# A change to a kernel

A Trainium2 kernel in Tile. Each change is traced through the code before it is run; then its result is given, and at the end why.

## The inputs

The reference program's inputs, by name, type and shape:

~~~text
x: float32 [6250, 256]
src: int32 [200000]
dst: int32 [200000]
L0_gnn_W: float32 [256, 256]
L0_gnn_b: float32 [256]
L0_mix_Wqkv: float32 [768, 256]
L0_mix_ln1_g: float32 [256]
L0_mix_ln1_b: float32 [256]
L0_mix_W1: float32 [256, 256]
L0_mix_b1: float32 [256]
L0_mix_W2: float32 [256, 256]
L0_mix_b2: float32 [256]
L0_mix_ln2_g: float32 [256]
L0_mix_ln2_b: float32 [256]
L0_ffn_gate_w: float32 [256, 8]
L0_ffn_gate_b: float32 [8]
L0_ffn_w1: float32 [8, 256, 1024]
L0_ffn_b1: float32 [8, 1024]
L0_ffn_w2: float32 [8, 1024, 256]
L0_ffn_b2: float32 [8, 256]
~~~

## The kernel

This version passes the check below. Parts that the changes do not touch are left out, as marked.

~~~python
from contextlib import ExitStack
import concourse.bass as bass
import concourse.tile as tile
from concourse import mybir
from concourse._compat import with_exitstack
F32 = mybir.dt.float32
BF16 = mybir.dt.bfloat16
I32 = mybir.dt.int32
U16 = mybir.dt.uint16
AF = mybir.ActivationFunctionType
OP = mybir.AluOpType
AX = mybir.AxisListType
PSUM = bass.MemoryType.PSUM
DRAM = bass.MemoryType.DRAM
P = 128
N_NODES = 6250
N_EDGES = 200000
D = 256
NB = 49
TAIL = N_NODES - (NB - 1) * P
NT = (N_EDGES + P - 1) // P
LAST = N_EDGES - (NT - 1) * P
NC = (NT + P - 1) // P
SE = 64
LP, LR = 125, 25
LN = 8
SN, ST = 112, 7
SW = 384
TRASH = 6400
AGR = TRASH + P
ND = (NB + 1) // 2
NDC = ND // 5
GN = 6
NG = 22
HID = NB * GN // 2
NGB = NB // 2
EB = 34
NGT = NGB * EB
NGC = (NGT + P - 1) // P
# ... lines 40 to 45 stand in the diff
CAP = 977
SLOTS = N_EXP * CAP
NCT = (CAP + P - 1) // P
EPS = 1e-5
FAR = 1.0e6
@with_exitstack
def graph_block_kernel(
    ctx: ExitStack,
    tc: tile.TileContext,
    x, src, dst, gnn_w, gnn_b, wqkv_t, ln1_g, ln1_b, w1_t, b1_c, w2_t, b2, ln2_g, ln2_b,
    gate_w, gate_b, fw1, fb1_c, fw2, fb2, out,
):
    nc = tc.nc
    V = nc.vector
    def rows(t):
        return P if t < NB - 1 else TAIL
    def node_rows(ap, t0, n):
        r = rows(t0)
        return ap[t0 * P:t0 * P + n * r, :].rearrange("(t p) d -> p t d", p=r)
    fours = [(t, 4) for t in range(0, NB - 1, 4)] + [(NB - 1, 1)]
    twos = [(t, 2) for t in range(0, NB - 1, 2)] + [(NB - 1, 1)]
    const = ctx.enter_context(tc.tile_pool(name="const", bufs=1))
    keep = ctx.enter_context(tc.tile_pool(name="keep", bufs=1))
    dram = ctx.enter_context(tc.tile_pool(name="dram", bufs=1, space=DRAM))
    def iota(pool, shape, name, pattern, base=0, mult=0, dtype=F32):
        o = pool.tile(shape, dtype, name=name)
        nc.gpsimd.iota(o, pattern=pattern, base=base, channel_multiplier=mult,
                       allow_small_or_imprecise_dtypes=True)
        return o
    g_dram = dram.tile([N_NODES, 3 * D], BF16, name="g_dram")
    agg = dram.tile([AGR, D], F32, name="agg")
    deg_dram = dram.tile([AGR, 1], F32, name="deg_dram")
    q_dram = dram.tile([len(twos), P, 2, 2 * P], F32, name="q_dram")
    xbuf = dram.tile([SLOTS, ROW], F32, name="xbuf")
    main = ExitStack()
    lists = main.enter_context(tc.tile_pool(name="lists", bufs=1))
    idx = lists.tile([P, NGC * P], I32, name="idx")
    rel = lists.tile([P, NGC * P], F32, name="rel")
    hiT = lists.tile([P, NDC, 2, 5 * NG], F32, name="hiT")
    loT = lists.tile([P, NDC, 2, 5 * NG], F32, name="loT")
    big = main.enter_context(tc.tile_pool(name="big", bufs=1))
    xs3 = big.tile([P, NB, 3 * D], BF16, name="xs3")
    xv = xs3.bitcast(F32)
    wpool = main.enter_context(tc.tile_pool(name="wts", bufs=1))
    mx = main.enter_context(tc.tile_pool(name="mx", bufs=1))
    mps = main.enter_context(tc.tile_pool(name="mmps", bufs=3, space=PSUM))
    early = ExitStack()
    raw = early.enter_context(tc.tile_pool(name="raw", bufs=1, side="right"))
    rwx = ExitStack()
    rw = rwx.enter_context(tc.tile_pool(name="raww", bufs=2, side="right"))
    rps = early.enter_context(tc.tile_pool(name="rawps", bufs=1, space=PSUM))
    kps = early.enter_context(tc.tile_pool(name="kvps", bufs=1, space=PSUM))
    LE = LR * SE
# ... lines 99 to 111 stand in the diff
    V.tensor_scalar(ident, jp, 0.0, None, op0=OP.is_equal)
    identb = const.tile([P, P], BF16, name="identb")
    V.tensor_copy(identb, ident)
    upto = const.tile([P, P], F32, name="upto")
    V.tensor_scalar(upto, jp, 0.0, None, op0=OP.is_ge)
    ones = const.tile([P, P], F32, name="ones")
    V.memset(ones, 1.0)
    pid = iota(const, [P, NB], "pid", [[P, NB]], mult=1)
    valid = const.tile([P, NB], F32, name="valid")
    V.tensor_scalar(valid, pid, float(N_NODES) - 0.5, None, op0=OP.is_lt)
    iota8 = iota(const, [P, N_EXP], "iota8", [[1, N_EXP]])
    iota8p = const.tile([P, N_EXP], F32, name="iota8p")
    V.tensor_scalar(iota8p, iota8, float(N_EXP), None, op0=OP.add)
    rowb = iota(const, [P, P], "rowb", [[1, P]], dtype=BF16)
    hib = iota(const, [P, NB * GN], "hib", [[1, NB * GN]], base=-HID, dtype=BF16)
    nz = SLOTS // P
    blank = raw.tile([P, nz, 2], F32, name="blank")
    V.memset(blank[:, :, 0:1], 0.0)
    V.memset(blank[:, :, 1:2].bitcast(I32), int(FAR))
    zeros = raw.tile([P, D], F32, name="zeros")
    V.memset(zeros, 0.0)
    mv = keep.tile([P, NB, 2], F32, name="mv")
    rstd = keep.tile([P, NB], F32, name="rstd")
    nmr = keep.tile([P, NB], F32, name="nmr")
    dinv = keep.tile([P, NB], F32, name="dinv")
    kvb = keep.tile([P, 2, 132], F32, name="kvb")
    base = keep.tile([P, N_EXP], F32, name="base")
    V.memset(base, 0.0)
    mstat = keep.tile([P, 6, 2], F32, name="mstat")
    V.memset(mstat, 1.0)
    def rsqrt(pool, o, v, add, name, bufs=1):
        r, w = v.shape
        def t(k):
            return pool.tile([P, w], F32, name=f"rs_{k}{name}", tag=f"rs_{k}{name}", bufs=bufs)[:r]
        h, s, y = t("h"), t("s"), t("y")
        V.tensor_scalar(h, v, add, -0.5, op0=OP.add, op1=OP.mult)
        V.tensor_scalar(y.bitcast(I32), h.bitcast(I32), -0.5, float(0x5F3759DF - 2 ** 22 - 2 ** 30),
                        op0=OP.mult, op1=OP.add)
        for k in range(3):
            V.tensor_mul(s, y, y)
            V.tensor_mul(s, s, h)
            V.scalar_tensor_tensor(o if k == 2 else y, s, 1.5, y, op0=OP.add, op1=OP.mult)
    def bank():
        return mps.tile([P, 512], F32, name="mm", tag="mm")
    def pair(tag, bufs, name):
        return mx.tile([P, 2, D], F32, name=name, tag=tag, bufs=bufs)
    def turn(s, r, n):
        tp = bank().rearrange("p (c m) -> p c m", c=2)
        for c in range(2):
# ... lines 161 to 205 stand in the diff
    V.tensor_scalar(p16, p16i, float(LN), None, op0=OP.mult)
    off16 = iota(raw, [P, P], "off16", [[1, P]])
    V.tensor_scalar(off16, off16, p16, None, op0=OP.subtract)
    grp = iota(raw, [P, ST], "grp", [[-16, ST]], mult=1)
# ... lines 210 to 326 stand in the diff
    V.tensor_scalar(selg, pg, pid[:, 0:1], None, op0=OP.is_equal)
    sel5 = raw.tile([P, 5, 5, NG], F32, name="sel5")
    V.memset(sel5, 0.0)
    for b in range(5):
        V.tensor_copy(sel5[:, b, b, :], selg)
    W = 5 * NG
# ... lines 333 to 388 stand in the diff
    gate_s = load_w(gate_w, N_EXP, "gate_s")
    b1_s = wpool.tile([P, 2], F32, name="b1_s")
    nc.sync.dma_start(b1_s, b1_c)
    g1_c = columns(ln1_g, "g1_c")
    be1_c = columns(ln1_b, "be1_c")
    gnn_b_s = spread(gnn_b, wpool, "gnn_b_s")
    ln1_g_s = spread(ln1_g, wpool, "ln1_g_s")
    lb_s = spread(ln1_b, wpool, "lb_s")
# ... lines 397 to 491 stand in the diff
        with tc.tile_pool(name="gp", bufs=1, side="right") as gp:
            def gbank(name, w=P):
                return rps.tile([P, 512], F32, name=name, tag="et_ps", bufs=2)[:, :w]
            di = gp.tile([P, NC, P], I32, name="di")
            si = gp.tile([P, NC, P], I32, name="si")
            nc.gpsimd.iota(di[:, NC - 1, :], pattern=[[1, P]], base=TRASH, channel_multiplier=0)
            V.memset(si[:, NC - 1, :], 0)
            for d, ap in ((di, dst), (si, src)):
                end = (NC - 1) * P * P
                nc.sync.dma_start(d[:, :NC - 1, :], ap[:end].rearrange("(c p e) -> p c e", p=P, e=P))
                w = (N_EDGES - end) // P
                nc.sync.dma_start(d[:w, NC - 1, :], ap[end:end + w * P].rearrange("(p e) -> p e", e=P))
                nc.sync.dma_start(d[w:w + 1, NC - 1, :LAST], ap[end + w * P:].rearrange("(p e) -> p e", p=1))
            nc.sync.dma_start(agg[N_NODES:N_NODES + 2 * P, :].rearrange("(t p) d -> p t d", p=P),
                              zeros.unsqueeze(1).to_broadcast([P, 2, D]))
            nc.sync.dma_start(agg[N_NODES + 2 * P:AGR, :], zeros[:AGR - N_NODES - 2 * P, :])
            trash = gp.tile([P, 1], F32, name="trash")
            V.tensor_scalar(trash, pid[:, 0:1], float(TRASH), None, op0=OP.add)
            dc = gp.tile([P, P], F32, name="dc")
            sc = gp.tile([P, P], I32, name="sc")
            def turned(c):
                for s, o in ((di, dc), (si, sc)):
                    cf = gp.tile([P, P], F32, name="cf", tag="dg")
                    V.tensor_copy(cf, s[:, c, :])
                    ct_ps = gbank("ct_ps")
                    nc.tensor.transpose(ct_ps, cf, ident)
                    V.tensor_copy(o, ct_ps)
            def merged(i):
# ... lines 520 to 528 left out
                V.scalar_tensor_tensor(fore, jp, 0.0, eq, op0=OP.is_lt, op1=OP.mult)
                rep = gp.tile([P, 1], F32, name="rep", tag="rep")
                V.tensor_reduce(rep, fore, AX.X, OP.add)
                V.tensor_scalar(rep, rep, 0.0, None, op0=OP.is_equal)
                to = gp.tile([P, 1], F32, name="to", tag="to")
                V.tensor_scalar(to, cur, trash, rep, op0=OP.subtract, op1=OP.mult)
                V.tensor_scalar(to, to, trash, None, op0=OP.add)
                toi = gp.tile([P, 1], I32, name="toi", tag="toi")
# ... lines 537 to 539 left out
            for c in range(NC):
                turned(c)
                with tc.For_i(0, P, 1) as i:
                    eq, toi = merged(i)
                    ct = gp.tile([P, 1], F32, name="ct", tag="ct")
                    V.tensor_reduce(ct, eq, AX.X, OP.add)
                    nc.gpsimd.indirect_dma_start(
                        out=deg_dram, out_offset=bass.IndirectOffsetOnAxis(ap=toi, axis=0),
                        in_=ct, in_offset=None, compute_op=OP.add)
# ... lines 549 to 555 stand in the diff
                    eq, toi = merged(i)
                    gi = gp.tile([P, 1], I32, name="gi", tag="gi")
                    V.tensor_copy(gi, sc[:, bass.ds(i, 1)])
                    g3 = gp.tile([P, 3 * D], BF16, name="g3", tag="g3")
                    nc.gpsimd.indirect_dma_start(
                        out=g3, out_offset=None, in_=g_dram,
                        in_offset=bass.IndirectOffsetOnAxis(ap=gi, axis=0))
# ... lines 563 to 566 left out
                        nc.tensor.matmul(sp_, eb, g3[:, h * D:(h + 1) * D], start=(h == 0), stop=(h == 2))
                    sm = gp.tile([P, D], F32, name="smg", tag="smg")
                    V.tensor_copy(sm, sp_)
                    nc.gpsimd.indirect_dma_start(
                        out=agg, out_offset=bass.IndirectOffsetOnAxis(ap=toi, axis=0),
                        in_=sm, in_offset=None, compute_op=OP.add)
            for t0, n in fours:
# ... lines 574 to 580 stand in the diff
    with tc.tile_pool(name="ga", bufs=GB, side="right") as ga, \
            tc.tile_pool(name="de", bufs=2, side="right") as de, \
            tc.tile_pool(name="gaps", bufs=2, space=PSUM) as gps, \
            tc.tile_pool(name="deps", bufs=1, space=PSUM) as dps, \
            tc.tile_pool(name="bups", bufs=2, space=PSUM) as bps, \
            tc.manual_schedule():
        sums = {}
        there = set()
        scatters = []
        def put_sum(t, ps):
            gi = t // 2
            if gi not in sums:
                sums[gi] = pair("G", 3, "ag")
            nc.scalar.copy(sums[gi][:, t % 2, :], ps)
# ... lines 595 to 607 left out
        def dense():
# ... lines 609 to 611 left out
            for u in range(ND + 1):
                for p in range(half):
# ... lines 614 to 626 left out
                    if made is not None:
                        uu, pp, oh = made
                        for i in range(2):
                            g = 2 * pp + i
                            w = GN if g < NG - 2 else 4
                            at = GN * g if g < NG - 1 else P - 4
# ... lines 633 to 671 left out
        def small(shape, name, bufs=2, dtype=F32):
# ... lines 673 to 744 left out
            def load(gi):
                if gi < NGR:
                    t0, n = twos[gi]
                    r = rows(t0)
                    xts[gi] = pair("X", 4, "xt")
                    nc.sync.dma_start(xts[gi][:r, :n, :], node_rows(x, t0, n))
                    qs[gi] = pair("Q", 2, "q")
                    nc.sync.dma_start(qs[gi][:, :, :n * r], q_dram[gi, :, :, :n * r])
# ... lines 753 to 816 left out
                    slot = slots[c] = mx.tile([P, 2, ROW], F32, name="slot", tag="slot", bufs=3)
# ... lines 818 to 912 left out
        G, Dn, S = gather(), dense(), rounds()
# ... lines 914 to 1033 left out
~~~

## The check

Each version is built for the chip and then run in the instruction-level simulator with its race detector on. The run must end, and the outputs must be finite and agree with the reference within bounds. A version can fail by a data race, a semaphore race, a deadlock, NaN or inf, wrong values, a read of memory that it has not written, or a refusal by the build. The simulator fills memory that was never written with NaN and refuses most reads of bytes that still belong to an earlier tile. Tile gives a tile its slot at its first write; tiles of one tag take their slots in the order in which the code first writes them, while other ready work may be reordered; a deadlock over slots is found when the kernel is built.

## Change 1, to the kernel above

~~~diff
--- before.py
+++ after.py
@@ -40,6 +40,8 @@
 GB = 11
 LAG = 8
 SIDE = 0.56
+NX = 6
+FIRST = 1.2
 ROW = 2 * D + 2
 N_EXP = 8
 DFF = 1024
@@ -99,13 +101,21 @@
     dl = raw.tile([LP, LE], I32, name="dl")
     for p0, p1 in ((0, 32), (32, 64), (64, 96), (96, LP)):
         nc.sync.dma_start(dl[p0:p1], dst[p0 * LE:p1 * LE].rearrange("(p e) -> p e", e=LE))
+    V.memset(xv[:, NB - 1, :], 0.0)
+    def load_w(ap, o, name, pool=wpool):
+        w = pool.tile([P, 2, o], F32, name=name)
+        nc.sync.dma_start(w, ap.rearrange("(c p) o -> p c o", p=P))
+        return w
+    def load_x(t0, n):
+        nc.sync.dma_start(xv[:rows(t0), t0:t0 + n, :D], node_rows(x, t0, n))
+    for f in fours[:2]:
+        load_x(*f)
+    wqkv_s = load_w(wqkv_t, 3 * D, "wqkv_s", raw)
+    for f in fours[2:]:
+        load_x(*f)
     nx = raw.tile([LP, 1], I32, name="nx")
     V.memset(nx, 9999)
     nc.sync.dma_start(nx[:LP - 1], dst[LE:].rearrange("(p e) -> p e", e=LE)[:, 0:1])
-    V.memset(xv[:, NB - 1, :], 0.0)
-    for t0, n in fours:
-        r = rows(t0)
-        nc.scalar.dma_start(xv[:r, t0:t0 + n, :D], node_rows(x, t0, n))
     reps = iota(raw, [P, SN * ST], "reps", [[LN, SN * ST]], dtype=mybir.dt.int16)
     jp = iota(const, [P, P], "jp", [[1, P]], mult=-1, dtype=I32)
     ident = const.tile([P, P], F32, name="ident")
@@ -161,45 +171,11 @@
             for i in range(n):
                 nc.tensor.transpose(tp[:, c, i * r:(i + 1) * r], s[:r, i, c * P:(c + 1) * P], ident[:r, :r])
         return tp
-    lastf = raw.tile([LP, LR], F32, name="lastf")
-    V.tensor_copy(lastf, dl[:, SE - 1::SE])
     oneb = raw.tile([P, 1], BF16, name="oneb")
     V.memset(oneb, 1.0)
-    cr_ps = rps.tile([P, 512], F32, name="cr_ps")
-    for g in range(LR):
-        lt = rw.tile([LP, SN * ST], BF16, name="lt", tag="lt", bufs=2)
-        V.tensor_scalar(lt, reps[:LP], lastf[:, g:g + 1], None, op0=OP.is_gt)
-        for k in range(ST):
-            nc.tensor.matmul(cr_ps[:SN, k:k + 1], lt[:, k * SN:(k + 1) * SN], oneb[:LP],
-                             start=(g == 0 and k == 0), stop=(g == LR - 1 and k == ST - 1))
-    at0 = raw.tile([SN, ST], F32, name="at0")
-    V.tensor_scalar(at0, cr_ps[:SN, :ST], float(SE), float(N_EDGES - SW), op0=OP.mult, op1=OP.min)
-    at0i = raw.tile([SN, ST], I32, name="at0i")
-    V.tensor_copy(at0i, at0)
-    one_by_one = (dst.rearrange("(n o) -> n o", o=1), src.rearrange("(n o) -> n o", o=1))
     nodef = iota(raw, [P, LN, ST], "nodef", [[1, LN], [LN * SN, ST]], mult=LN)
     negn = raw.tile([P, LN, ST], F32, name="negn")
     V.tensor_scalar(negn, nodef, -1.0, 0.5, op0=OP.mult, op1=OP.add)
-    cnt = raw.tile([SN, LN, ST], F32, name="cnt")
-    for k in range(ST):
-        er = rw.tile([SN, SW], I32, name="er", tag="er", bufs=3)
-        nc.gpsimd.indirect_dma_start(
-            out=er, out_offset=None, in_=one_by_one[0],
-            in_offset=bass.IndirectOffsetOnAxis(ap=at0i[:, k:k + 1], axis=0))
-        for i in range(LN):
-            if k % 2 == 0:
-                jr = rw.tile([SN, SW], BF16, name="jr", tag="jr", bufs=1)
-                V.tensor_scalar(jr, er, nodef[:SN, i, k:k + 1], None, op0=OP.is_lt, op1=OP.add,
-                                accum_out=cnt[:, i, k:k + 1])
-            else:
-                ja = rw.tile([SN, SW], BF16, name="ja", tag="ja", bufs=1)
-                nc.scalar.activation(ja, er, AF.Sign, bias=negn[:SN, i, k:k + 1],
-                                     accum_out=cnt[:, i, k:k + 1])
-    V.tensor_scalar(cnt[:, :, 1::2], cnt[:, :, 1::2], -0.5, float(SW // 2), op0=OP.mult, op1=OP.add)
-    full = raw.tile([SN, ST], F32, name="full")
-    V.tensor_scalar(full, at0, float(N_EDGES - SW) - 0.5, None, op0=OP.is_lt)
-    V.scalar_tensor_tensor(full, cnt[:, LN - 1, :], float(SW) - 0.5, full, op0=OP.is_ge, op1=OP.mult)
-    V.tensor_tensor(cnt, cnt, at0.unsqueeze(1).to_broadcast([SN, LN, ST]), op=OP.add)
     p16i = iota(raw, [P, 1], "p16i", [[0, 1]], mult=1, dtype=I32)
     V.tensor_scalar(p16i, p16i, 15, None, op0=OP.bitwise_and)
     p16 = raw.tile([P, 1], F32, name="p16")
@@ -210,117 +186,25 @@
     grp2 = raw.tile([P, ST], F32, name="grp2")
     V.tensor_scalar(grp2, grp, 0.0, None, op0=OP.is_ge)
     V.scalar_tensor_tensor(grp, grp, 15.5, grp2, op0=OP.is_lt, op1=OP.mult)
-    mask = raw.tile([SN, LN * ST, ST], F32, name="mask")
-    V.tensor_tensor(mask, cnt.rearrange("p i k -> p (i k)").unsqueeze(2).to_broadcast([SN, LN * ST, ST]),
-                    grp[:SN].unsqueeze(1).to_broadcast([SN, LN * ST, ST]), op=OP.mult)
-    sm_ps = rps.tile([P, 512], F32, name="sm_ps")
-    be_ps = cr_ps[:, 64:64 + NB]
-    for i in range(LN):
-        pick = rw.tile([P, P], F32, name="pick", tag="pick")
-        V.tensor_scalar(pick, off16, float(i), None, op0=OP.is_equal)
-        nc.tensor.matmul(be_ps, pick[:SN], mask[:, i * ST:(i + 1) * ST, :].rearrange("p k c -> p (k c)"),
-                         start=(i == 0), stop=(i == LN - 1))
-    begin = raw.tile([P, NB + 1], F32, name="begin")
-    V.memset(begin[:, NB:], float(N_EDGES))
-    V.tensor_copy(begin[:, :NB], be_ps)
     nxt = raw.tile([P, P], F32, name="nxt")
     V.tensor_scalar(nxt, jp, -1.0, None, op0=OP.is_equal)
     wrap = raw.tile([P, P], F32, name="wrap")
     V.tensor_scalar(wrap, jp, float(P - 1), None, op0=OP.is_equal)
-    nx_ps = sm_ps[:, :NB]
-    nc.tensor.matmul(nx_ps, nxt, begin[:, :NB], start=True, stop=False)
-    nc.tensor.matmul(nx_ps, wrap, begin[:, 1:], start=False, stop=True)
-    deg = raw.tile([P, NB], F32, name="deg")
-    V.tensor_tensor(deg, nx_ps, begin[:, :NB], op=OP.subtract)
-    rsqrt(raw, dinv, deg, 1.0, "d")
-    V.memset(mv, 0.0)
-    for t in range(NB):
-        r = rows(t)
-        six = rw.tile([P, 6], F32, name="six", tag="six", bufs=4)
-        V.bn_stats(six[:r], xv[:r, t, :D])
-        V.bn_aggr(mv[:r, t, :], six[:r])
-    rsqrt(raw, rstd, mv[:, :, 1], EPS, "x")
-    V.scalar_tensor_tensor(nmr, mv[:, :, 0], -1.0, rstd, op0=OP.mult, op1=OP.mult)
-    def four(name):
-        t = mx.tile([P, 2 * ROW], F32, name=name, tag="slot", bufs=3)
-        return t[:, :4 * D].rearrange("p (t d) -> p t d", d=D)
-    def in_parts(t0, n, xs):
-        r = rows(t0)
-        part = [xs3[:r, t0:t0 + n, c * D:(c + 1) * D] for c in range(3)]
-        nc.scalar.copy(part[0], xs[:r, :n, :])
-        rest = four("rest")
-        V.tensor_tensor(rest[:r, :n, :], xs[:r, :n, :], part[0], op=OP.subtract)
-        nc.scalar.copy(part[1], rest[:r, :n, :])
-        V.tensor_tensor(part[2], rest[:r, :n, :], part[1], op=OP.subtract)
-    def graph_rows(load):
-        w = raw.tile([P, NB], F32, name="w", tag="w")
-        V.tensor_mul(w, rstd, dinv)
-        nb = raw.tile([P, NB], F32, name="nb", tag="nb")
-        V.scalar_tensor_tensor(nb, mv[:, :, 0], -1.0, w, op0=OP.mult, op1=OP.mult)
-        for t0, n in fours:
-            r = rows(t0)
-            if load:
-                nc.sync.dma_start(xv[:r, t0:t0 + n, :D], node_rows(x, t0, n))
-            xs = four("xs")
-            for i in range(n):
-                t = t0 + i
-                if i % 2 == 0:
-                    V.tensor_scalar(xs[:r, i, :], xv[:r, t, :D], mv[:r, t, 0:1], w[:r, t:t + 1],
-                                    op0=OP.subtract, op1=OP.mult)
-                else:
-                    nc.scalar.activation(xs[:r, i, :], xv[:r, t, :D], AF.Identity,
-                                         bias=nb[:r, t:t + 1], scale=w[:r, t:t + 1])
-            in_parts(t0, n, xs)
-            nc.sync.dma_start(node_rows(g_dram, t0, n), xs3[:r, t0:t0 + n, :])
-            if load:
-                nc.sync.dma_start(node_rows(agg, t0, n), xs[:r, :n, :])
-    graph_rows(False)
     sel0 = raw.tile([P, P], F32, name="sel0")
     V.tensor_scalar(sel0, ones, pid[:, 0:1], None, op0=OP.mult)
     V.tensor_scalar(sel0, sel0, 0.0, None, op0=OP.is_equal)
-    fb_ps = sm_ps[:, 64:64 + NGB]
-    nc.tensor.matmul(fb_ps, sel0, begin[:, 1:2 * NGB:2], start=True, stop=True)
-    fb = raw.tile([P, NGB], F32, name="fb")
-    V.tensor_copy(fb, fb_ps)
-    fd = raw.tile([P, NGB], F32, name="fd")
-    V.tensor_copy(fd[:, 0:1], fb[:, 0:1])
-    V.tensor_tensor(fd[:, 1:], fb[:, 1:], fb[:, :NGB - 1], op=OP.subtract)
     past = iota(raw, [P, NGC, NGB], "past", [[P, NGC], [-EB, NGB]], mult=1)
     V.tensor_scalar(past, past, 0.0, None, op0=OP.is_ge)
     nth = raw.tile([P, NGC], F32, name="nth")
     V.tensor_reduce(nth, past, AX.X, OP.add)
-    V.tensor_tensor(past, past, fd.unsqueeze(1).to_broadcast([P, NGC, NGB]), op=OP.mult)
-    gst = raw.tile([P, NGC], F32, name="gst")
-    V.tensor_reduce(gst, past, AX.X, OP.add)
     rid = iota(raw, [P, NGC], "rid", [[P, NGC]], mult=1)
     goff = raw.tile([P, NGC], F32, name="goff")
     V.scalar_tensor_tensor(goff, nth, -float(EB), rid, op0=OP.mult, op1=OP.add)
     V.tensor_scalar(goff, goff, float(EB), float(P), op0=OP.add, op1=OP.mult)
-    V.tensor_add(gst, gst, goff)
+    nfirst = raw.tile([P, NGC], F32, name="nfirst")
+    V.tensor_scalar(nfirst, nth, 2.0 * P, -float(P), op0=OP.mult, op1=OP.add)
     gov = raw.tile([P, NGC], F32, name="gov")
     V.tensor_scalar(gov, rid, float(NGT) - 0.5, None, op0=OP.is_lt)
-    V.scalar_tensor_tensor(gov, gst, float(N_EDGES - P) + 0.5, gov, op0=OP.is_gt, op1=OP.mult)
-    gsi = raw.tile([P, NGC], I32, name="gsi")
-    V.tensor_scalar(gsi, gst, float(N_EDGES - P), None, op0=OP.min)
-    nfirst = raw.tile([P, NGC], F32, name="nfirst")
-    V.tensor_scalar(nfirst, nth, 2.0 * P, -float(P), op0=OP.mult, op1=OP.add)
-    for c0 in range(0, NGC, 4):
-        m = min(4, NGC - c0)
-        et = [rps.tile([P, 512], F32, name="et_ps", tag="et_ps", bufs=2) for _ in range(2)]
-        for c in range(c0, c0 + m):
-            for o, a, e, f in zip(("gd", "gs"), one_by_one, et, (nfirst, None)):
-                w = rw.tile([P, P], I32, name=o, tag=o)
-                nc.gpsimd.indirect_dma_start(
-                    out=w, out_offset=None, in_=a,
-                    in_offset=bass.IndirectOffsetOnAxis(ap=gsi[:, c:c + 1], axis=0))
-                wf = w.bitcast(F32)
-                if f is None:
-                    V.tensor_copy(wf, w)
-                else:
-                    V.tensor_scalar(wf, w, f[:, c:c + 1], None, op0=OP.subtract)
-                nc.tensor.transpose(e[:, (c - c0) * P:(c - c0 + 1) * P], wf, ident)
-        for o, e in zip((rel, idx), et):
-            nc.scalar.copy(o[:, c0 * P:(c0 + m) * P], e[:, :m * P])
     pg = iota(raw, [P, NG], "pg", [[GN, NG]])
     V.tensor_scalar(pg[:, NG - 1:], pg[:, NG - 1:], -2.0, None, op0=OP.add)
     selg = raw.tile([P, NG], F32, name="selg")
@@ -333,56 +217,28 @@
     size = raw.tile([P, 1], F32, name="size")
     V.tensor_scalar(size, pid[:, 0:1], float(GN * (NG - 2)) - 0.5, -2.0, op0=OP.is_gt, op1=OP.mult)
     V.tensor_scalar(size, size, float(GN), None, op0=OP.add)
-    picked = []
-    for k, (v, w) in enumerate(((begin, NDC), (pid, NDC), (size, 1))):
-        o = sm_ps[:W, 128 + 16 * k:128 + 16 * k + w]
-        for b in range(5):
-            rhs = v if w == 1 else v[:, 2 * b:NB:10]
-            nc.tensor.matmul(o, sel5[:, b].rearrange("p a g -> p (a g)"), rhs, start=(b == 0), stop=(b == 4))
-        t = raw.tile([P, w], F32, name=f"picked{k}")
-        V.tensor_copy(t[:W], o)
-        picked.append(t)
-    first, node0, gsize = picked
-    ei = raw.tile([P, NDC], I32, name="ei")
-    V.tensor_scalar(ei[:W], first[:W], float(N_EDGES - 2 * P), None, op0=OP.min)
-    vend = raw.tile([P, NDC], F32, name="vend")
-    for c in range(NDC):
-        wd, ws, hs = (rw.tile([P, 2 * P], I32, name=o, tag=o) for o in ("wd", "ws", "hs"))
-        for o, a in zip((wd, ws), one_by_one):
-            nc.gpsimd.indirect_dma_start(
-                out=o[:W], out_offset=None, in_=a,
-                in_offset=bass.IndirectOffsetOnAxis(ap=ei[:W, c:c + 1], axis=0))
-        kf = wd.bitcast(F32)
-        V.tensor_scalar(kf[:W], wd[:W], node0[:W, c:c + 1], None, op0=OP.subtract)
-        vl = rw.tile([P, 2 * P], F32, name="vl", tag="vl")
-        V.tensor_scalar(vl[:W], kf[:W], 0.0, None, op0=OP.is_ge)
-        V.scalar_tensor_tensor(vl[:W], kf[:W], gsize[:W], vl[:W], op0=OP.is_lt, op1=OP.mult)
-        V.tensor_copy(vend[:W, c:c + 1], vl[:W, 2 * P - 1:])
-        V.tensor_scalar(hs[:W], ws[:W], 7, None, op0=OP.arith_shift_right)
-        V.tensor_scalar(ws[:W], ws[:W], P - 1, None, op0=OP.bitwise_and)
-        V.scalar_tensor_tensor(kf[:W], hs[:W], float(GN), kf[:W], op0=OP.mult, op1=OP.add)
-        V.scalar_tensor_tensor(kf[:W], kf[:W], -float(HID + 200), vl[:W], op0=OP.add, op1=OP.mult)
-        V.tensor_scalar(kf[:W], kf[:W], 200.0, None, op0=OP.add)
-        lf = hs.bitcast(F32)
-        V.tensor_copy(lf[:W], ws[:W])
-        for v, o in ((kf, hiT), (lf, loT)):
-            et_ps = rps.tile([P, 512], F32, name="et_ps", tag="et_ps", bufs=2)
-            for h in range(2):
-                nc.tensor.transpose(et_ps[:, h * W:(h + 1) * W], v[:W, h * P:(h + 1) * P], ident[:W, :W])
-            nc.scalar.copy(o[:, c].rearrange("p h g -> p (h g)"), et_ps[:, :2 * W])
-    def load_w(ap, o, name, pool=wpool):
-        w = pool.tile([P, 2, o], F32, name=name)
-        nc.sync.dma_start(w, ap.rearrange("(c p) o -> p c o", p=P))
-        return w
-    def spread(ap, pool, name, n=D, tag=""):
-        w = pool.tile([P, n], F32, name=name, tag=tag or name)
+    hmask = raw.tile([P, 4, 32], F32, name="hmask")
+    nc.gpsimd.iota(hmask, pattern=[[-32, 4], [0, 32]], base=0, channel_multiplier=1,
+                   allow_small_or_imprecise_dtypes=True)
+    hm2 = raw.tile([P, 4, 32], F32, name="hm2")
+    V.tensor_scalar(hm2, hmask, 0.0, None, op0=OP.is_ge)
+    V.scalar_tensor_tensor(hmask, hmask, 31.0, hm2, op0=OP.is_le, op1=OP.mult)
+    vas = []
+    for i in range(2):
+        va = raw.tile([P, 2, 129], F32, name=f"va{i}")
+        V.memset(va[:, :, 128:129], 1.0)
+        vas.append(va)
+    V.memset(mv, 0.0)
+    odd = raw.tile([P, 6], F32, name="odd")
+    V.memset(odd, 0.0)
+    def spread(ap, pool, name, n=D):
+        w = pool.tile([P, n], F32, name=name)
         nc.sync.dma_start(w, bass.AP(tensor=ap.tensor, offset=ap.offset, ap=[[0, P], [1, n]]))
         return w
     def columns(ap, name):
         w = wpool.tile([P, 2], F32, name=name)
         nc.sync.dma_start(w, ap.rearrange("(c p) -> p c", p=P))
         return w
-    wqkv_s = load_w(wqkv_t, 3 * D, "wqkv_s", raw)
     gnn_w_s = load_w(gnn_w, D, "gnn_w_s")
     w1_s = load_w(w1_t, D, "w1_s")
     w2_s = load_w(w2_t, D, "w2_s")
@@ -397,95 +253,356 @@
     ln2_g_s = spread(ln2_g, wpool, "ln2_g_s")
     ln2_b_s = spread(ln2_b, wpool, "ln2_b_s")
     gate_b_s = spread(gate_b, wpool, "gate_b_s", N_EXP)
-    hmask = raw.tile([P, 4, 32], F32, name="hmask")
-    nc.gpsimd.iota(hmask, pattern=[[-32, 4], [0, 32]], base=0, channel_multiplier=1,
-                   allow_small_or_imprecise_dtypes=True)
-    hm2 = raw.tile([P, 4, 32], F32, name="hm2")
-    V.tensor_scalar(hm2, hmask, 0.0, None, op0=OP.is_ge)
-    V.scalar_tensor_tensor(hmask, hmask, 31.0, hm2, op0=OP.is_le, op1=OP.mult)
     b2_s = spread(b2, raw, "b2_s")
-    V.tensor_add(lb_s, lb_s, b2_s)
-    vas = []
-    for i in range(2):
-        va = raw.tile([P, 2, 129], F32, name=f"va{i}")
-        V.memset(va[:, :, 128:129], 1.0)
-        vas.append(va)
     kv_ps = kps.tile([P, 2, 132], F32, name="kv_ps")
+    cr_ps = rps.tile([P, 512], F32, name="cr_ps")
+    sm_ps = rps.tile([P, 512], F32, name="sm_ps")
+    one_by_one = (dst.rearrange("(n o) -> n o", o=1), src.rearrange("(n o) -> n o", o=1))
+    begin = raw.tile([P, NB + 1], F32, name="begin")
+    V.memset(begin[:, NB:], float(N_EDGES))
+    def x_stats(t0, t1):
+        for t in range(t0, t1):
+            r = rows(t)
+            six = rw.tile([P, 6], F32, name="six", tag="six", bufs=4)
+            V.bn_stats(six[:r], xv[:r, t, :D])
+            V.bn_aggr(mv[:r, t, :], six[:r])
+            yield
+        rsqrt(raw, rstd[:, t0:t1], mv[:, t0:t1, 1], EPS, f"x{t1 - t0}")
+        V.scalar_tensor_tensor(nmr[:, t0:t1], mv[:, t0:t1, 0], -1.0, rstd[:, t0:t1], op0=OP.mult, op1=OP.mult)
+        yield
+    def four(name):
+        t = mx.tile([P, 2 * ROW], F32, name=name, tag="slot", bufs=3)
+        return t[:, :4 * D].rearrange("p (t d) -> p t d", d=D)
+    def in_parts(t0, n, xs):
+        r = rows(t0)
+        part = [xs3[:r, t0:t0 + n, c * D:(c + 1) * D] for c in range(3)]
+        nc.scalar.copy(part[0], xs[:r, :n, :])
+        yield
+        rest = four("rest")
+        V.tensor_tensor(rest[:r, :n, :], xs[:r, :n, :], part[0], op=OP.subtract)
+        yield
+        nc.scalar.copy(part[1], rest[:r, :n, :])
+        yield
+        V.tensor_tensor(part[2], rest[:r, :n, :], part[1], op=OP.subtract)
+    def row_weights():
+        w = raw.tile([P, NB], F32, name="w", tag="w")
+        V.tensor_mul(w, rstd, dinv)
+        nb = raw.tile([P, NB], F32, name="nb", tag="nb")
+        V.scalar_tensor_tensor(nb, mv[:, :, 0], -1.0, w, op0=OP.mult, op1=OP.mult)
+        return w, nb
+    def graph_rows(t0, n, w, nb, load):
+        r = rows(t0)
+        if load:
+            nc.sync.dma_start(xv[:r, t0:t0 + n, :D], node_rows(x, t0, n))
+        xs = four("xs")
+        for i in range(n):
+            t = t0 + i
+            if i % 2 == 0:
+                V.tensor_scalar(xs[:r, i, :], xv[:r, t, :D], mv[:r, t, 0:1], w[:r, t:t + 1],
+                                op0=OP.subtract, op1=OP.mult)
+            else:
+                nc.scalar.activation(xs[:r, i, :], xv[:r, t, :D], AF.Identity,
+                                     bias=nb[:r, t:t + 1], scale=w[:r, t:t + 1])
+        yield
+        yield from in_parts(t0, n, xs)
+        nc.sync.dma_start(node_rows(g_dram, t0, n), xs3[:r, t0:t0 + n, :])
+        if load:
+            nc.sync.dma_start(node_rows(agg, t0, n), xs[:r, :n, :])
+        yield
+    def all_of(g):
+        for _ in g:
+            pass
+    found = {}
+    def search():
+        lastf = raw.tile([LP, LR], F32, name="lastf")
+        V.tensor_copy(lastf, dl[:, SE - 1::SE])
+        for g in range(LR):
+            lt = rw.tile([LP, SN * ST], BF16, name="lt", tag="lt", bufs=2)
+            V.tensor_scalar(lt, reps[:LP], lastf[:, g:g + 1], None, op0=OP.is_gt)
+            for k in range(ST):
+                nc.tensor.matmul(cr_ps[:SN, k:k + 1], lt[:, k * SN:(k + 1) * SN], oneb[:LP],
+                                 start=(g == 0 and k == 0), stop=(g == LR - 1 and k == ST - 1))
+            if g % 3 == 2:
+                yield
+        at0 = raw.tile([SN, ST], F32, name="at0")
+        V.tensor_scalar(at0, cr_ps[:SN, :ST], float(SE), float(N_EDGES - SW), op0=OP.mult, op1=OP.min)
+        at0i = raw.tile([SN, ST], I32, name="at0i")
+        V.tensor_copy(at0i, at0)
+        ers = []
+        def window(k):
+            er = rw.tile([SN, SW], I32, name="er", tag="er", bufs=4)
+            nc.gpsimd.indirect_dma_start(
+                out=er, out_offset=None, in_=one_by_one[0],
+                in_offset=bass.IndirectOffsetOnAxis(ap=at0i[:, k:k + 1], axis=0))
+            ers.append(er)
+        for k in range(4):
+            window(k)
+        for t0 in (8, 16):
+            yield from x_stats(t0, t0 + 8)
+        cnt = raw.tile([SN, LN, ST], F32, name="cnt")
+        for k in range(0, ST, 2):
+            for i in range(LN):
+                jr = rw.tile([SN, SW], BF16, name="jr", tag="jr", bufs=1)
+                V.tensor_scalar(jr, ers[k], nodef[:SN, i, k:k + 1], None, op0=OP.is_lt, op1=OP.add,
+                                accum_out=cnt[:, i, k:k + 1])
+                if k + 1 < ST:
+                    ja = rw.tile([SN, SW], BF16, name="ja", tag="ja", bufs=1)
+                    nc.scalar.activation(ja, ers[k + 1], AF.Sign, bias=negn[:SN, i, k + 1:k + 2],
+                                         accum_out=cnt[:, i, k + 1:k + 2])
+                if i % 2:
+                    yield
+            for kk in (k + 4, k + 5):
+                if kk < ST:
+                    window(kk)
+        V.tensor_scalar(cnt[:, :, 1::2], cnt[:, :, 1::2], -0.5, float(SW // 2), op0=OP.mult, op1=OP.add)
+        full = found["full"] = raw.tile([SN, ST], F32, name="full")
+        V.tensor_scalar(full, at0, float(N_EDGES - SW) - 0.5, None, op0=OP.is_lt)
+        V.scalar_tensor_tensor(full, cnt[:, LN - 1, :], float(SW) - 0.5, full, op0=OP.is_ge, op1=OP.mult)
+        V.tensor_tensor(cnt, cnt, at0.unsqueeze(1).to_broadcast([SN, LN, ST]), op=OP.add)
+        mask = raw.tile([SN, LN * ST, ST], F32, name="mask")
+        V.tensor_tensor(mask, cnt.rearrange("p i k -> p (i k)").unsqueeze(2).to_broadcast([SN, LN * ST, ST]),
+                        grp[:SN].unsqueeze(1).to_broadcast([SN, LN * ST, ST]), op=OP.mult)
+        be_ps = cr_ps[:, 64:64 + NB]
+        for i in range(LN):
+            pick = rw.tile([P, P], F32, name="pick", tag="pick")
+            V.tensor_scalar(pick, off16, float(i), None, op0=OP.is_equal)
+            nc.tensor.matmul(be_ps, pick[:SN], mask[:, i * ST:(i + 1) * ST, :].rearrange("p k c -> p (k c)"),
+                             start=(i == 0), stop=(i == LN - 1))
+        yield
+        V.tensor_copy(begin[:, :NB], be_ps)
+        nx_ps = sm_ps[:, :NB]
+        nc.tensor.matmul(nx_ps, nxt, begin[:, :NB], start=True, stop=False)
+        nc.tensor.matmul(nx_ps, wrap, begin[:, 1:], start=False, stop=True)
+        yield
+        deg = raw.tile([P, NB], F32, name="deg")
+        V.tensor_tensor(deg, nx_ps, begin[:, :NB], op=OP.subtract)
+        rsqrt(raw, dinv, deg, 1.0, "d")
+        yield
+    def edge_lists():
+        fb_ps = sm_ps[:, 64:64 + NGB]
+        nc.tensor.matmul(fb_ps, sel0, begin[:, 1:2 * NGB:2], start=True, stop=True)
+        fb = raw.tile([P, NGB], F32, name="fb")
+        V.tensor_copy(fb, fb_ps)
+        fd = raw.tile([P, NGB], F32, name="fd")
+        V.tensor_copy(fd[:, 0:1], fb[:, 0:1])
+        V.tensor_tensor(fd[:, 1:], fb[:, 1:], fb[:, :NGB - 1], op=OP.subtract)
+        V.tensor_tensor(past, past, fd.unsqueeze(1).to_broadcast([P, NGC, NGB]), op=OP.mult)
+        gst = raw.tile([P, NGC], F32, name="gst")
+        V.tensor_reduce(gst, past, AX.X, OP.add)
+        V.tensor_add(gst, gst, goff)
+        V.scalar_tensor_tensor(gov, gst, float(N_EDGES - P) + 0.5, gov, op0=OP.is_gt, op1=OP.mult)
+        gsi = raw.tile([P, NGC], I32, name="gsi")
+        V.tensor_scalar(gsi, gst, float(N_EDGES - P), None, op0=OP.min)
+        picked = []
+        for k, (v, w) in enumerate(((begin, NDC), (pid, NDC), (size, 1))):
+            o = sm_ps[:W, 128 + 16 * k:128 + 16 * k + w]
+            for b in range(5):
+                rhs = v if w == 1 else v[:, 2 * b:NB:10]
+                nc.tensor.matmul(o, sel5[:, b].rearrange("p a g -> p (a g)"), rhs, start=(b == 0), stop=(b == 4))
+            t = raw.tile([P, w], F32, name=f"picked{k}")
+            V.tensor_copy(t[:W], o)
+            picked.append(t)
+        first, node0, gsize = picked
+        ei = raw.tile([P, NDC], I32, name="ei")
+        V.tensor_scalar(ei[:W], first[:W], float(N_EDGES - 2 * P), None, op0=OP.min)
+        yield
+        def gathered(c):
+            return [rw.tile([P, P], I32, name=o, tag=o) for o in ("gd", "gs")]
+        def fetch(tiles, r, at):
+            for w, a in zip(tiles, one_by_one):
+                nc.gpsimd.indirect_dma_start(out=w[:r], out_offset=None, in_=a,
+                                             in_offset=bass.IndirectOffsetOnAxis(ap=at, axis=0))
+        got = {}
+        def ask(c):
+            if c < NGC:
+                got[c] = [rw.tile([P, P], I32, name=o, tag=o) for o in ("gd", "gs")]
+                fetch(got[c], P, gsi[:, c:c + 1])
+            elif c < NGC + NDC:
+                d = c - NGC
+                got[c] = [rw.tile([P, 2 * P], I32, name=o, tag=o) for o in ("wd", "ws")]
+                fetch(got[c], W, ei[:W, d:d + 1])
+        vend = found["vend"] = raw.tile([P, NDC], F32, name="vend")
+        ask(0)
+        ask(1)
+        yield
+        yield
+        et = None
+        for c in range(NGC):
+            if c % 4 == 0:
+                et = [rps.tile([P, 512], F32, name="et_ps", tag="et_ps", bufs=2) for _ in range(2)]
+            gd, gs = got.pop(c)
+            gf, gf2 = gd.bitcast(F32), gs.bitcast(F32)
+            V.tensor_scalar(gf, gd, nfirst[:, c:c + 1], None, op0=OP.subtract)
+            V.tensor_copy(gf2, gs)
+            yield
+            for e, w in zip(et, (gf, gf2)):
+                nc.tensor.transpose(e[:, c % 4 * P:(c % 4 + 1) * P], w, ident)
+            ask(c + 2)
+            yield
+            if c % 4 == 3 or c == NGC - 1:
+                for o, e in zip((rel, idx), et):
+                    nc.scalar.copy(o[:, (c - c % 4) * P:(c + 1) * P], e[:, :(c % 4 + 1) * P])
+                yield
+        for c in range(NDC):
+            wd, ws = got.pop(NGC + c)
+            hs = rw.tile([P, 2 * P], I32, name="hs", tag="hs")
+            kf = wd.bitcast(F32)
+            V.tensor_scalar(kf[:W], wd[:W], node0[:W, c:c + 1], None, op0=OP.subtract)
+            vl = rw.tile([P, 2 * P], F32, name="vl", tag="vl", bufs=1)
+            V.tensor_scalar(vl[:W], kf[:W], 0.0, None, op0=OP.is_ge)
+            V.scalar_tensor_tensor(vl[:W], kf[:W], gsize[:W], vl[:W], op0=OP.is_lt, op1=OP.mult)
+            V.tensor_copy(vend[:W, c:c + 1], vl[:W, 2 * P - 1:])
+            yield
+            V.tensor_scalar(hs[:W], ws[:W], 7, None, op0=OP.arith_shift_right)
+            V.tensor_scalar(ws[:W], ws[:W], P - 1, None, op0=OP.bitwise_and)
+            V.scalar_tensor_tensor(kf[:W], hs[:W], float(GN), kf[:W], op0=OP.mult, op1=OP.add)
+            yield
+            V.scalar_tensor_tensor(kf[:W], kf[:W], -float(HID + 200), vl[:W], op0=OP.add, op1=OP.mult)
+            V.tensor_scalar(kf[:W], kf[:W], 200.0, None, op0=OP.add)
+            lf = hs.bitcast(F32)
+            V.tensor_copy(lf[:W], ws[:W])
+            yield
+            for v, o in ((kf, hiT), (lf, loT)):
+                et_ps = rps.tile([P, 512], F32, name="et_ps", tag="et_ps", bufs=2)
+                for h in range(2):
+                    nc.tensor.transpose(et_ps[:, h * W:(h + 1) * W], v[:W, h * P:(h + 1) * P], ident[:W, :W])
+                nc.scalar.copy(o[:, c].rearrange("p h g -> p (h g)"), et_ps[:, :2 * W])
+            ask(NGC + c + 2)
+            yield
+        V.scalar_tensor_tensor(vend[:W], first[:W], float(N_EDGES - 2 * P) - 0.5, vend[:W], op0=OP.is_lt, op1=OP.mult)
+    def checked():
+        hl = LE // 2
+        for i, w in ((0, hl), (1, hl - 1)):
+            sh = rw.tile([LP, hl], BF16, name="sh", tag="sh", bufs=1)
+            V.tensor_tensor(sh[:, :w], dl[:, i * hl:i * hl + w], dl[:, i * hl + 1:i * hl + w + 1], op=OP.is_gt)
+            if w < hl:
+                V.tensor_tensor(sh[:, w:], dl[:, LE - 1:], nx, op=OP.is_gt)
+            V.tensor_reduce(odd[:LP, 5 * i:5 * i + 1], sh, AX.X, OP.add)
+            yield
+        V.tensor_reduce(odd[:W, 1:2], found["vend"][:W], AX.X, OP.add)
+        V.tensor_reduce(odd[:SN, 2:3], found["full"], AX.X, OP.add)
+        V.tensor_reduce(odd[:, 3:4], gov, AX.X, OP.add)
+        wide = raw.tile([1, NGB], F32, name="wide")
+        V.tensor_tensor(wide, begin[:1, 2:2 * NGB + 1:2], begin[:1, 1:2 * NGB:2], op=OP.subtract)
+        V.tensor_scalar(wide, wide, float(EB * P) + 0.5, None, op0=OP.is_gt)
+        V.tensor_reduce(odd[:1, 4:5], wide, AX.X, OP.add)
+        yield
+    def first_chain():
+        yield from search()
+        yield from x_stats(24, 36)
+        yield from x_stats(36, NB)
+        w, nb = row_weights()
+        lists = edge_lists()
+        live = True
+        for f in fours:
+            for _ in graph_rows(*f, w, nb, False):
+                yield
+                if live:
+                    live = next(lists, "end") != "end"
+        if live:
+            yield from lists
+        yield from checked()
     def blanks(t, n):
         r = min(P, SLOTS - t * P)
         slots = xbuf[t * P:t * P + n * r, :].rearrange("(t p) d -> p t d", p=r)
         for c in range(2):
             nc.sync.dma_start(slots[:, :, c * D:(c + 1) * D], zeros[:r].unsqueeze(1).to_broadcast([r, n, D]))
         nc.sync.dma_start(slots[:, :, 2 * D:], blank[:r, :n, :])
-    def first_pass(gi):
-        t0, n = twos[gi]
-        r = rows(t0)
-        nn = n * r
-        xt = pair("X", 4, "xt")
-        nc.sync.dma_start(xt[:r, :n, :], node_rows(x, t0, n))
-        xn = pair("S", 3, "xn")
-        for i in range(n):
-            nc.scalar.activation(xn[:r, i, :], xt[:r, i, :], AF.Identity,
-                                 bias=nmr[:r, t0 + i:t0 + i + 1], scale=rstd[:r, t0 + i:t0 + i + 1])
-        tp = turn(xn, r, n)
-        xnt = pair("B", 4, "xnt")
-        nc.scalar.copy(xnt[:, :, :nn], tp[:, :, :nn])
-        qp = bank().rearrange("p (c m) -> p c m", c=2)
-        for g in range(2):
-            for c in range(2):
-                nc.tensor.matmul(qp[:, g, :nn], wqkv_s[:, c, g * P:(g + 1) * P], xnt[:, c, :nn],
-                                 start=(c == 0), stop=(c == 1))
-        ex = pair("Q", 2, "ex")
-        nc.scalar.activation(ex[:, :, :nn], qp[:, :, :nn], AF.Exp)
-        re = pair("G", 3, "re")
-        nc.scalar.activation(re[:, :, :nn], qp[:, :, :nn], AF.Relu)
-        V.scalar_tensor_tensor(ex[:, :, :nn], ex[:, :, :nn], 1.0, re[:, :, :nn], op0=OP.min, op1=OP.add)
-        nc.sync.dma_start(q_dram[gi, :, :, :nn], ex[:, :, :nn])
-        for i in range(n):
-            t = t0 + i
-            kp = bank()
-            for c in range(2):
-                nc.tensor.matmul(kp[:r, :], xnt[:, c, i * r:i * r + r], wqkv_s[:, c, D:3 * D],
-                                 start=(c == 0), stop=(c == 1))
-            ek = rw.tile([P, D], F32, name="ek", tag="ek", bufs=1)
-            nc.scalar.activation(ek[:r], kp[:r, :D], AF.Exp)
-            rk = rw.tile([P, D], F32, name="rk", tag="rk", bufs=1)
-            nc.scalar.activation(rk[:r], kp[:r, :D], AF.Relu)
-            va = vas[t % 2]
-            nc.scalar.copy(va[:r, :, 0:128], kp[:r, D:].rearrange("p (g m) -> p g m", g=2))
-            V.scalar_tensor_tensor(ek[:r], ek[:r], 1.0, rk[:r], op0=OP.min, op1=OP.add)
+    def first_passes():
+        NGR = len(twos)
+        xts, xnts = {}, {}
+        late = []
+        def load(gi):
+            if NX <= gi < NGR:
+                t0, n = twos[gi]
+                xts[gi] = pair("X", 4, "xt")
+                nc.sync.dma_start(xts[gi][:rows(t0), :n, :], node_rows(x, t0, n))
+        def normed(gi):
+            t0, n = twos[gi]
+            r = rows(t0)
+            xn = pair("S", 3, "xn")
+            for i in range(n):
+                v = xts[gi][:r, i, :] if gi >= NX else xv[:r, t0 + i, :D]
+                nc.scalar.activation(xn[:r, i, :], v, AF.Identity,
+                                     bias=nmr[:r, t0 + i:t0 + i + 1], scale=rstd[:r, t0 + i:t0 + i + 1])
+            return xn
+        def turned(gi, xn):
+            t0, n = twos[gi]
+            tp = turn(xn, rows(t0), n)
+            xnts[gi] = pair("B", 4, "xnt")
+            nc.scalar.copy(xnts[gi][:, :, :n * rows(t0)], tp[:, :, :n * rows(t0)])
+        def outer(t, r, ek, va):
             for g in range(2):
                 nc.tensor.matmul(kv_ps[:, g, :129], ek[:r, g * P:(g + 1) * P], va[:r, g, :],
                                  start=(t == 0 and g == 0), stop=(t == NB - 1 and g == 1))
-    for gi in range(len(twos)):
-        first_pass(gi)
-        z0, z1 = (nz * k // (len(twos) - 1) for k in (gi, gi + 1))
-        blanks(*((z0, z1 - z0) if gi < len(twos) - 1 else (nz, 1)))
-    for g in range(2):
-        V.tensor_tensor(kvb[:, g, 0:128], kv_ps[:, g, 0:128], hmask.rearrange("p a b -> p (a b)"), op=OP.mult)
-        V.tensor_scalar(kvb[:, g, 128:132], hmask[:, :, 0], kv_ps[:, g, 128:129], None, op0=OP.mult)
-    odd = raw.tile([P, 6], F32, name="odd")
-    V.memset(odd, 0.0)
-    hl = LE // 2
-    for i, w in ((0, hl), (1, hl - 1)):
-        sh = rw.tile([LP, hl], BF16, name="sh", tag="sh", bufs=1)
-        V.tensor_tensor(sh[:, :w], dl[:, i * hl:i * hl + w], dl[:, i * hl + 1:i * hl + w + 1], op=OP.is_gt)
-        if w < hl:
-            V.tensor_tensor(sh[:, w:], dl[:, LE - 1:], nx, op=OP.is_gt)
-        V.tensor_reduce(odd[:LP, 5 * i:5 * i + 1], sh, AX.X, OP.add)
-    V.tensor_reduce(odd[:W, 1:2], vend[:W], AX.X, OP.add)
-    V.tensor_reduce(odd[:SN, 2:3], full, AX.X, OP.add)
-    V.tensor_reduce(odd[:, 3:4], gov, AX.X, OP.add)
-    wide = raw.tile([1, NGB], F32, name="wide")
-    V.tensor_tensor(wide, begin[:1, 2:2 * NGB + 1:2], begin[:1, 1:2 * NGB:2], op=OP.subtract)
-    V.tensor_scalar(wide, wide, float(EB * P) + 0.5, None, op0=OP.is_gt)
-    V.tensor_reduce(odd[:1, 4:5], wide, AX.X, OP.add)
-    odd_ps = sm_ps[:, 192:198]
-    nc.tensor.matmul(odd_ps, ones, odd, start=True, stop=True)
-    bad = raw.tile([1, 1], F32, name="bad")
-    V.tensor_reduce(bad, odd_ps[:1], AX.X, OP.add)
-    badi = raw.tile([1, 1], I32, name="badi")
-    V.tensor_scalar(badi, bad, 0.5, None, op0=OP.is_gt)
+        turned(0, normed(0))
+        yield
+        for gi in range(NGR):
+            t0, n = twos[gi]
+            r = rows(t0)
+            nn = n * r
+            load(gi + 3)
+            xnt = xnts.pop(gi)
+            qp = bank().rearrange("p (c m) -> p c m", c=2)
+            for g in range(2):
+                for c in range(2):
+                    nc.tensor.matmul(qp[:, g, :nn], wqkv_s[:, c, g * P:(g + 1) * P], xnt[:, c, :nn],
+                                     start=(c == 0), stop=(c == 1))
+            ex = pair("Q", 2, "ex")
+            nc.scalar.activation(ex[:, :, :nn], qp[:, :, :nn], AF.Exp)
+            re = pair("G", 3, "re")
+            nc.scalar.activation(re[:, :, :nn], qp[:, :, :nn], AF.Relu)
+            xn = normed(gi + 1) if gi + 1 < NGR else None
+            yield
+            if late:
+                outer(*late.pop())
+            V.scalar_tensor_tensor(ex[:, :, :nn], ex[:, :, :nn], 1.0, re[:, :, :nn], op0=OP.min, op1=OP.add)
+            nc.sync.dma_start(q_dram[gi, :, :, :nn], ex[:, :, :nn])
+            for i in range(n):
+                kp = bank()
+                for c in range(2):
+                    nc.tensor.matmul(kp[:r, :], xnt[:, c, i * r:i * r + r], wqkv_s[:, c, D:3 * D],
+                                     start=(c == 0), stop=(c == 1))
+                ek = rw.tile([P, D], F32, name="ek", tag="ek", bufs=1)
+                nc.scalar.activation(ek[:r], kp[:r, :D], AF.Exp)
+                rk = rw.tile([P, D], F32, name="rk", tag="rk", bufs=1)
+                nc.scalar.activation(rk[:r], kp[:r, :D], AF.Relu)
+                va = vas[i]
+                nc.scalar.copy(va[:r, :, 0:128], kp[:r, D:].rearrange("p (g m) -> p g m", g=2))
+                yield
+                V.scalar_tensor_tensor(ek[:r], ek[:r], 1.0, rk[:r], op0=OP.min, op1=OP.add)
+                if i == 0 and xn is not None:
+                    turned(gi + 1, xn)
+                late.append((t0 + i, r, ek, va))
+                yield
+                if i == 0 and n > 1:
+                    outer(*late.pop())
+            z0, z1 = (nz * k // (NGR - 1) for k in (gi, gi + 1))
+            blanks(*((z0, z1 - z0) if gi < NGR - 1 else (nz, 1)))
+        outer(*late.pop())
+        yield
+    with tc.manual_schedule():
+        all_of(x_stats(0, 8))
+        V.tensor_add(lb_s, lb_s, b2_s)
+        F, C = first_passes(), first_chain()
+        f = c = 0
+        live = [True, True]
+        while any(live):
+            if live[1]:
+                live[1] = next(C, "end") != "end"
+                c += 1
+            while live[0] and (f < FIRST * c or not live[1]):
+                live[0] = next(F, "end") != "end"
+                f += 1
+        for g in range(2):
+            V.tensor_tensor(kvb[:, g, 0:128], kv_ps[:, g, 0:128], hmask.rearrange("p a b -> p (a b)"), op=OP.mult)
+            V.tensor_scalar(kvb[:, g, 128:132], hmask[:, :, 0], kv_ps[:, g, 128:129], None, op0=OP.mult)
+        odd_ps = sm_ps[:, 192:198]
+        nc.tensor.matmul(odd_ps, ones, odd, start=True, stop=True)
+        bad = raw.tile([1, 1], F32, name="bad")
+        V.tensor_reduce(bad, odd_ps[:1], AX.X, OP.add)
+        badi = raw.tile([1, 1], I32, name="badi")
+        V.tensor_scalar(badi, bad, 0.5, None, op0=OP.is_gt)
     rwx.close()
     flag = nc.values_load(badi[0:1, 0:1], min_val=0, max_val=1)
     with tc.If(flag == 1):
@@ -549,7 +666,9 @@
             dg2 = gp.tile([P, AGR // P], F32, name="dg2")
             nc.sync.dma_start(dg2, deg_dram.rearrange("(t p) o -> p (t o)", p=P))
             rsqrt(gp, dinv, dg2[:, :NB], 1.0, "g")
-            graph_rows(True)
+            w, nb = row_weights()
+            for f in fours:
+                all_of(graph_rows(*f, w, nb, True))
             for c in range(NC):
                 turned(c)
                 with tc.For_i(0, P, 1) as i:
@@ -574,7 +693,7 @@
                 r = rows(t0)
                 xs = four("xs")
                 nc.sync.dma_start(xs[:r, :n, :], node_rows(agg, t0, n))
-                in_parts(t0, n, xs)
+                all_of(in_parts(t0, n, xs))
             V.memset(rel, -1.0)
             V.memset(hiT, 400.0)
     early.close()
~~~

### Trace

1. Hunks in order.
- Constants: `NX = 6`, `FIRST = 1.2`.
- Loads: `load_w` and `load_x` move up, and `x` now goes through `nc.sync` around `wqkv_s`.
- The search, statistics, graph rows, edge lists and checks are removed as straight code. They return as generators: `x_stats`, `graph_rows`, `search`, `edge_lists`, `checked`.
- Tags touched: `er` goes to 4 buffers and `vl` to 1. `slot`, `gd`, `gs`, `wd`, `ws` and `et_ps` keep their counts.
- `spread` loses its `tag` argument. `hmask`, `vas` and `odd` move earlier.
- `first_pass` becomes `first_passes`, with `normed`, `turned`, a delayed `outer`, and reads of `xv` for `gi < NX`.
- A `manual_schedule` block interleaves `F` (passes) with `C` (search and lists).
- The fallback path uses `row_weights` and `all_of`.

2. Loads. `load_x` fills `xv[:rows(t0), t0:t0 + n, :D]`. The memset of block `NB - 1` comes first in code, so its partial last block is ordered by the overlap. `wqkv_s` is loaded before use. All operands are DMA-legal.

3. PSUM and space. Banks: `mps` 3, `cr_ps`, `sm_ps`, `et_ps` 2, `kv_ps` 1, in all 8. SBUF: one more `er` is 384 x 4 = 1536 bytes and one fewer `vl` is 1024 bytes; the split rsqrt scratch is small. The total cannot be formed from the printed lines. Whether a left-out line still passes `tag` to `spread` cannot be read either.

4. Slots under a fixed order. Can `ek` (bufs=1) block? For i=0, `late.append`, then `outer(*late.pop())` precedes the next `ek`. For i=1 the pop sits under `if late:` in the next trip, also before `ek`. The last trip has n=1 and pops after the loop. `va = vas[i]` has the same order. Closed by `if late: outer(*late.pop())`.

5. `er`: four windows are taken. After k=0, tiles 0 and 1 have been read and windows 4 and 5 are issued; after k=2, window 6. `gd`/`gs`: `ask(c + 2)` follows the transposes of c, so the slot's readers come first. NGC = (816 + 127) // 128 = 7, so c=5 and c=6 ask for the first two `wd`. `ask(NGC + c + 2)` follows the transposes of `kf` and `lf`. No cycle appears.

6. `et_ps`: two are open per four chunks, copied out at `c % 4 == 3 or c == NGC - 1` before the next pair. `mm`: between `qp`, `kp` and the turn's bank, each predecessor's readers are already in code. `X`: `load(gi + 3)` leaves three tiles outstanding of four.

7. `xv` reuse. `in_parts` overwrites `xs3`, the same bytes as `xv`. Are the direct reads `xv[:r, t0 + i, :D]` for gi 0..5 issued earlier? The counts of both generators are needed.

8. Steps of `F`. Call 1 does `turned(0, normed(0))`. Call 2 is gi=0 with `normed(1)`. Each pass with n=2 yields once after `normed(gi + 1)` and twice per i, five in all. So `normed(gi + 1)` is in call 2 + 5*gi: `normed(2)` 7, `normed(3)` 12, `normed(4)` 17, `normed(5)` 22, `normed(12)` 57.

9. Calls of `C`. `if g % 3 == 2: yield` over 25 values yields at g = 2, 5, ..., 23, eight calls. Call 9 finishes g=24, issues four windows and does t=8 of `x_stats(8, 16)`. t=15 is call 16. The `rsqrt` writing `rstd[:, 8:16]` and the write of `nmr[:, 8:16]` are call 17. `x_stats(16, 24)` takes calls 18 to 26. Counting takes 4 x 4 = 16 calls, to 42, then three yields, to 45. `x_stats(24, 36)` takes 46 to 57, its rsqrt being 58; `x_stats(36, 49)` takes 59 to 71, its rsqrt being 72. `graph_rows` starts at call 73.

10. Step 7 closes: by call 73, `f` has passed 86, and `normed(5)` was call 22. The `xv` reads come first in code and the later writes wait on them.

11. Next question: do the statistics precede their readers? `normed` reads `nmr[:r, t0 + i:...]` as bias and `rstd[...]` as scale. The loop does one `C` call, then `F` while `f < FIRST * c`. At c=1, f reaches 2; c=5 gives 6; c=10 gives 12; c=13 (15.6) gives 16; c=14 (16.8) gives 17.

12. `F` call 17 is therefore issued at c=14. It contains `normed(4)`, t0=8, reading `nmr` and `rstd` columns 8 and 9. Columns written by then: 0 to 7, from `all_of(x_stats(0, 8))`. `C` has only done bn statistics of t=8..13; columns 8 to 15 are written in call 17, three calls later.

13. Is there another writer? `rstd` and `nmr` come from `keep` and no printed line clears them; `V.memset(mv, 0.0)` clears only `mv`. The old straight code ran the full-width rsqrt before any pass; that is gone. A dependency tracker orders accesses as traced, so the later write waits for this read, not the reverse. In the printed order the activation takes bytes nobody wrote.

14. Could the order be rescued? Under `tc.manual_schedule()` code order stands, and even a reordering scheduler would have to keep the traced read ahead of the write. The count would need `C` at call 17 when `F` makes call 17; 1.2 steps of `F` per `C` call puts `F` ahead.

15. Other columns. `normed(5)` is call 22, at c=18: written. `normed(8)` is call 37, at c=31, after 26: written. `normed(12)` is call 57, at c=47, against rsqrt at 58: unwritten again. `normed(13)` and `normed(14)`, at c=52 and c=56, likewise. `normed(18)`, call 87, falls at c=72, just after the write. So t = 8, 9 and 24 to 29 read too early.

16. The Trainium skill's ScalarE page has activation compute func(scale * in + bias), so the NaN fill of the unwritten scale and bias would go straight into `xn`, then through the transposes and `kv_ps` if the read were let through.

17. Remaining places. `dinv` is written in call 45, before `row_weights`. `begin`, `found["vend"]` and `found["full"]` are set before `checked`. The fallback `graph_rows` is drained by `all_of`. None adds a fault.

18. Weighing: the early read of `nmr`/`rstd` columns 8 and 9 is certain on every schedule, since it is fixed by the traced order. The forecast is a read of never-written memory, with NaN as its visible sign.

Verdict before the run: it reads memory that it has not written, or goes out of bounds (chance of passing: 4 in 100).

### Result

The version read memory that it had not written, or went out of bounds.

~~~text
RuntimeError: Attempt to read data for sbuf tensor nmr_155 (id: 30) accessed memory that's uninitialized
~~~

## Trying a fix

Steps 12 and 15 found this: `nmr_155` is `nmr`, and the first unwritten read is the bias in `normed(4)`, columns 8 and 9. The pace `FIRST = 1.2` is the fault; a pace at most 56/57 puts `normed(4)` and `normed(12)` after their statistics.

~~~diff
--- before.py
+++ after.py
@@ -42,5 +42,5 @@
 SIDE = 0.56
 NX = 6
-FIRST = 1.2
+FIRST = 0.9
 ROW = 2 * D + 2
 N_EXP = 8
~~~

At 0.9, `F` call 17 falls at c=18, after `C` call 17; call 57 falls at c=63, after call 58; call 87 falls at c=96, after call 72. `normed(5)`, call 22, comes at c=24, still before `graph_rows` overwrites `xv` from call 73. No buffer count or space total changes, and the tags of `F` and `C` are separate, so the new order should bring no slot deadlock. A value fault hidden by the early stop remains possible. Chance of passing: 90 in 100.

The patched version passed the check.

The run confirms that `FIRST = 0.9` removes the early read; the patched version was not run on a chip. It cures the fault by issuing the writes first, and gives up the 1.2 pace, so the passes advance less per step of `C`. The try is one call early on `xv`: call 73 only reads `xv` into `xs`, and the first overwrite, in `in_parts`, is in call 74; `normed(5)` still comes first. The order still rests on yield counts. Widening `all_of(x_stats(0, 8))` to 16 blocks alone would leave columns 24 to 29 uncovered.

## Why change 1 failed

The rule comes from the code and the message: a write issued after its reader cannot supply it. Tile orders accesses as traced, so it holds the write behind the read. Before the change, the full-width `rsqrt` and `nmr` lines stood before every `first_pass`.

On a chip the results would be wrong too (not run): the ScalarE skill page gives func(scale * in + bias), so leftover SBUF bytes would scale and shift the rows.

The trace in hindsight. Steps 8 to 13 decided it, and the recount bears them out.

Step 15 is false in one count: "`normed(13)` and `normed(14)`, at c=52 and c=56". `normed(13)` is `F` call 62 and is admitted at c=51 (61.2 exceeds 61); 56 is right. Its columns 26 and 27 are still unwritten, since that `rsqrt` is `C` call 58.

Step 18's "with NaN as its visible sign" is false: the simulator refused the uninitialised read itself.

Step 1's "`load_w` and `load_x` move up" is false for `load_x`, without effect on the verdict: only `load_w` moves, and `load_x` is a new function in place of the inline `nc.scalar.dma_start` loop.

Step 3 left the SBUF total open; the build succeeded, so space did not stop it. The second group, columns 24 to 29, was not reached by the failing run; the patched version's pace covers it as well.

To carry over. When straight code is split into generators advanced at a ratio, count the calls to each producer's write and each consumer's read. Check every column group, not just the first one filled ahead of the loop.
